# A change to a kernel

A Trainium2 kernel in raw Bass. Each change is traced through the code before it is run; then its result is given, and at the end why.

## The inputs

From the reference program:

~~~python
kernel_name = 'mk_adj_ffn_d1_adj_r2_1f863c'
_drawn_inputs = setup_inputs
def setup_inputs(seed: int=0):
    np.random.seed(seed)
    _w = jnp.asarray
    def _rec_inputs():
        import jax
        import jax.numpy as jnp
        _gk = jax.random.key(seed)
        x = -0.0002928 + 1 * jax.random.normal(jax.random.fold_in(_gk, 1), (32, 256, 256), jnp.float32)
        _a = jax.random.bernoulli(jax.random.fold_in(_gk, 2), 0.0625, (256, 256))
        adj = _a.astype(jnp.int32)
        return (x, adj)
    x, adj = _rec_inputs()
    def _L0_gnn_setup():
        import jax, jax.numpy as jnp
        import numpy as np
        D_MODEL = 256
        NUM_HEADS = 8
        D_HEAD = D_MODEL // NUM_HEADS
        B, N = (4, 1024)
        key = jax.random.key(seed)
        ks = jax.random.split(key, 10)
        s = 1.0 / np.sqrt(D_MODEL)
        inp = {'h': jax.random.normal(ks[0], (B, N, D_MODEL), dtype=jnp.float32), 'adj': jax.random.randint(ks[1], (N, N), 0, 2, dtype=jnp.int32), 'Wq': jax.random.uniform(ks[2], (D_MODEL, D_MODEL), jnp.float32, -s, s), 'bq': jax.random.uniform(ks[3], (D_MODEL,), jnp.float32, -s, s), 'Wk': jax.random.uniform(ks[4], (D_MODEL, D_MODEL), jnp.float32, -s, s), 'bk': jax.random.uniform(ks[5], (D_MODEL,), jnp.float32, -s, s), 'Wv': jax.random.uniform(ks[6], (D_MODEL, D_MODEL), jnp.float32, -s, s), 'bv': jax.random.uniform(ks[7], (D_MODEL,), jnp.float32, -s, s), 'Wo': jax.random.uniform(ks[8], (D_MODEL, D_MODEL), jnp.float32, -s, s), 'bo': jax.random.uniform(ks[9], (D_MODEL,), jnp.float32, -s, s)}
        return inp
    _L0_gnn_all = _L0_gnn_setup()
    _L0_gnn_in = {k: v for k, v in _L0_gnn_all.items() if k in ('Wq', 'bq', 'Wk', 'bk', 'Wv', 'bv', 'Wo', 'bo')}
    del _L0_gnn_all
    def _L0_ffn_setup():
        import jax, jax.numpy as jnp
        import numpy as np
        NEXPERTS = 16
        key = jax.random.key(seed)
        k1, k2, k3, k4 = jax.random.split(key, 4)
        B, S, D = (4, 1024, 256)
        E, Sets, F = (16, 4, 32)
        scale = 0.02
        return {'x': jax.random.normal(k1, (B, S, D), dtype=jnp.float32), 'controller': jax.random.normal(k2, (D, E, Sets), dtype=jnp.float32) * scale, 'f1': jax.random.normal(k3, (D, E, Sets, F), dtype=jnp.float32) * scale, 'f2': jax.random.normal(k4, (E, Sets, F, D), dtype=jnp.float32) * scale}
    _L0_ffn_all = _L0_ffn_setup()
    _L0_ffn_in = {k: v for k, v in _L0_ffn_all.items() if k in ('controller', 'f1', 'f2')}
    del _L0_ffn_all
    return {'x': x, 'adj': adj, 'L0_gnn_Wq': _L0_gnn_in['Wq'], 'L0_gnn_bq': _L0_gnn_in['bq'], 'L0_gnn_Wk': _L0_gnn_in['Wk'], 'L0_gnn_bk': _L0_gnn_in['bk'], 'L0_gnn_Wv': _L0_gnn_in['Wv'], 'L0_gnn_bv': _L0_gnn_in['bv'], 'L0_gnn_Wo': _L0_gnn_in['Wo'], 'L0_gnn_bo': _L0_gnn_in['bo'], 'L0_ffn_controller': _L0_ffn_in['controller'], 'L0_ffn_f1': _L0_ffn_in['f1'], 'L0_ffn_f2': _L0_ffn_in['f2']}
def setup_inputs(seed=0):
    import zlib
    import numpy as np
    out = dict(_drawn_inputs(seed))
    spreads = {}
    factors = {'L0_gnn_bq': 28.886, 'L0_gnn_bk': 64.0, 'L0_gnn_bv': 2.804}
    for name, (base, spread) in spreads.items():
        noise = np.random.default_rng([zlib.crc32(name.encode()), seed]).standard_normal(out[name].shape)
        drawn = base * np.exp(spread * noise) if base else spread * noise
        out[name] = jnp.asarray(drawn.astype(out[name].dtype))
    for name, factor in factors.items():
        out[name] = (out[name] * factor).astype(out[name].dtype)
    return out
~~~

## The kernel

This version passes the check below. Parts that the changes do not touch are left out, as marked.

~~~python
from contextlib import ExitStack
import numpy as np
import concourse.bass as bass
from concourse import mybir
F32 = mybir.dt.float32
F32R = mybir.dt.float32r
BF16 = mybir.dt.bfloat16
I32 = mybir.dt.int32
ALU = mybir.AluOpType
ACT = mybir.ActivationFunctionType
AX = mybir.AxisListType
P = 128
HEADS = 8
# ... lines 14 to 17 left out
def gnn_moe_kernel(nc, x, adj, Wq, bq, Wk, bk, Wv, bv, Wo, bo, controller, f1, f2, out):
    B, N, D = x.shape
    DH = D // HEADS
    KT = D // P
    QT = N // P
    G = HEADS * DH // P
    HPG = P // DH
    PAIRS = HEADS // 2
    SCALE = float(1.0 / np.sqrt(DH))
    TILES = B * N // P
# ... lines 28 to 33 left out
    GPT = P // T
    CG = CT * GPT
# ... lines 36 to 43 left out
    assert D == 2 * P and N == 2 * P and DH == 32 and ES == 64 and F == 32 and CG == P and B % 4 == 0
    scratch = nc.dram_tensor("scratch", (CHUNKS * CG, ES * D), F32, kind="Internal").ap()
    def by_group(c, q):
        rows = slice(c * CG, c * CG + CG) if isinstance(c, int) else bass.ds(c * CG, CG)
        return scratch[rows, 4 * q * D:4 * (q + 1) * D]
    def by_expert(c, tile):
        first = c * CG + GPT * tile
        rows = slice(first, first + GPT) if isinstance(c, int) else bass.ds(first, GPT)
# ... lines 52 to 54 left out
    with ExitStack() as ctx:
        def sb(name, shape, dt=F32):
            return ctx.enter_context(nc.sbuf_tensor(name, shape, dt))
        def sem(name):
            return ctx.enter_context(nc.semaphore(name))
# ... lines 60 to 68 left out
        mvr = sb("mvr", [P, QT, 2])
# ... lines 70 to 78 left out
        sums = sb("sums", [P, HEADS, QT])
        rsum = sb("rsum", [P, HEADS, QT])
        nanv = sb("nanv", [P, 2, QT])
# ... lines 82 to 89 left out
        PTs = place("PTs", [P, HEADS, QT * N])
# ... lines 91 to 94 left out
        rexp = place("rexp", [P, QT, D])
# ... lines 96 to 129 left out
        M = (bank[7], bank[3])
# ... lines 131 to 134 left out
        x_in = [sem("x_in0"), sem("x_in1")]
        consts = sem("consts")
        zeroed = sem("zeroed")
        setup_dve = sem("setup_dve")
        wt_ready = sem("wt_ready")
        wt_saved = sem("wt_saved")
        dve_chain = sem("dve_chain")
        act_chain = sem("act_chain")
        ln_done = sem("ln_done")
        bo_added = sem("bo_added")
        bias_ready, bias_done = sem("bias_ready"), sem("bias_done")
        root_done = sem("root_done")
        last_in = [sem(f"last_in{i}") for i in range(CT // 2)]
        hT_ready, hT_saved = sem("hT_ready"), sem("hT_saved")
        q_ready, q_saved = sem("q_ready"), sem("q_saved")
        k_ready, k_saved = sem("k_ready"), sem("k_saved")
        q_high, k_high = sem("q_high"), sem("k_high")
        stacked = [[sem("stacked00"), sem("stacked01")], [sem("stacked10"), sem("stacked11")]]
        v_ready, v_saved = sem("v_ready"), sem("v_saved")
        s_ready = sem("s_ready")
        max_done = sem("max_done")
        exp_done = sem("exp_done")
        pt_ready = sem("pt_ready")
# ... lines 158 to 164 stand in the diff
        res_done = sem("res_done")
        h2_done = sem("h2_done")
        h2T_ready, h2T_saved = sem("h2T_ready"), sem("h2T_saved")
        log_ready, perm_done = sem("log_ready"), sem("perm_done")
        pbt_ready = sem("pbt_ready")
        perm_saved = sem("perm_saved")
        sel_ready = sem("sel_ready")
        sel_dve, sel_act = sem("sel_dve"), sem("sel_act")
        in_ready = sem("in_ready")
        in_dve, in_act = sem("in_dve"), sem("in_act")
        f2_ready = sem("f2_ready")
        st_dve, st_act = sem("st_dve"), sem("st_act")
        moved = [sem(f"moved{i}") for i in range(SLOTS)]
        gathered = [sem(f"gathered{i}") for i in range(SLOTS)]
        sc_ready = sem("sc_ready")
        fin_done = sem("fin_done")
        out_done = sem("out_done")
        block = ctx.enter_context(nc.Block())
        def in_loop(n):
            return not isinstance(n, int)
        def batches(eng, body):
            body(0, 0, False)
            body(1, 1, False)
            with eng.Fori(1, B // 2 - 2) as i:
                for par in range(2):
                    body(i * 2 + par, par, False)
            for b in range(B - 4, B):
                body(b, b % 2, b == B - 1)
        def xbatch(v, b):
            return v[:, b * QT:b * QT + QT, :] if isinstance(b, int) else v[:, bass.ds(b * QT, QT), :]
        def xtile(i):
            return X1[:, i, :] if isinstance(i, int) else X1[:, bass.ds(i, 1), :].rearrange("p o d -> p (o d)")
        def prev(b):
            return b - 1
        def s_bank(n):
            return S[n % 3]
        def copy_selected(copy, tile, hf):
            first = GPT * tile + 4 * hf
            return copy(XS[:, :, :, first:first + 4].rearrange("p k e (j two) -> p k e j two", two=2),
# ... lines 204 to 228 left out
        def _(sp):
            def load_x(b, par):
                if in_loop(b) or (b - par) * 8 > 0:
                    sp.wait_ge(x_in[par], (b - par) * 8)
                sp.dma_start(xbatch(X1, b), xbatch(xt, b)).then_inc(x_in[par], 16)
            def stack_parts(b, par):
                sp.wait_ge(q_saved, b + 1)
                sp.wait_ge(k_saved, b + 1)
                for j in range(HPG):
                    for r in range(4):
                        if not (isinstance(b, int) and b == 0 and j < 2 and r > 1):
# ... lines 240 to 246 left out
            with sp.Fori(1, B // 2 - 2) as i:
# ... lines 248 to 252 left out
            for b in range(B - 4, B):
# ... lines 254 to 295 left out
        def _(pool):
            nc.gpsimd.memset(ident[:, :], 0.0).then_inc(consts, 1)
            pool.wait_ge(consts, 1)
            nc.gpsimd.affine_select(out=ident[:, :], in_=ident[:, :], compare_op=ALU.not_equal, fill=1.0, base=0,
                                    pattern=[[-1, P]], channel_multiplier=1).then_inc(consts, 1)
            for r in range(2):
                nc.gpsimd.memset(permT[r][:, :], 0.0).then_inc(zeroed, 1)
            values = np.linspace(0.0, 1e-6, T).astype(np.float32)
            for t in range(T):
                nc.gpsimd.memset(tie[:, 0, t:t + 1], float(values[t])).then_inc(zeroed, 1)
            pool.wait_ge(bias_done, 1)
            def add_bo(b, par, last):
                pool.wait_ge(ln_done, b + 1)
                xb = xbatch(X1, b)
                nc.gpsimd.tensor_tensor(xb, xb, bob[:, :, :], ALU.add).then_inc(bo_added, 1)
            def clear(r):
                nc.gpsimd.memset(permT[r][:, :], 0.0).then_inc(zeroed, 1)
            def norm_unit(n):
                if n >= NORMS:
                    pool.wait_ge(sel_ready, (n - NORMS + 1) * UT)
                if n == CHUNKS * UNITS - UNITS // 2:
                    pool.wait_ge(late_root, 1)
                for t in range(UT):
                    tile = n * UT + t
# ... lines 320 to 333 stand in the diff
            pool.wait_ge(max_done, B * 8)
            clear(3)
            pool.wait_ge(bo_added, B)
            clear(4)
            pool.wait_ge(rbc_ready, B)
            norm_unit(3)
            pool.wait_ge(wo_ready, B)
            clear(5)
            pool.wait_ge(onorm_done, B)
            clear(6)
            for n in range(4, CHUNKS * UNITS):
                norm_unit(n)
        @block.tensor
        def _(pe):
            pe.wait_ge(consts, 2)
            def keep_busy(times):
                for _ in range(times):
                    nc.tensor.matmul(bank[5][:, 0:P], ident[:, :], ident[:, :], start=True, stop=True)
            keep_busy(16)
            for w in range(4):
                pe.wait_ge(w_in[w], 16)
                for ob in range(KT):
# ... lines 356 to 366 left out
            def h_transpose(b):
                pe.wait_ge(ln_done, b + 1)
                if in_loop(b) or b > 0:
                    pe.wait_ge(v_saved, b)
                for t in range(QT):
                    for k in range(KT):
                        last = nc.tensor.transpose(M[0][:, k * N + t * P:k * N + t * P + P],
# ... lines 374 to 381 left out
            def q_project(b):
                pe.wait_ge(hT_saved, b + 1)
                if isinstance(b, int) and b < 3:
                    if in_loop(b) or b > 0:
                        pe.wait_ge(q_saved, b)
                else:
                    if in_loop(b) or b - 2 > 0:
                        pe.wait_ge(res_done, b - 2)
                project(0, M[1], q_ready)
            def k_project(b):
                pe.wait_ge(hT_saved, b + 1)
                project(1, M[0], k_ready)
            def v_project(b):
                pe.wait_ge(k_saved, b + 1)
                for t in range(QT):
                    for k in range(KT):
                        last = nc.tensor.matmul(M[0][:, t * D:t * D + D], hT[:, k, t * P:t * P + P], WT[:, 2, k, :],
                                                start=(k == 0), stop=(k == KT - 1))
                last.then_inc(v_ready, 1)
            def scores(b, par, n):
                pr, t = divmod(n, 2)
                if pr < 2 and t == 0:
                    pe.wait_ge(stacked[par][pr], 128 * (b // 2 + 1) if isinstance(b, int) else (b - par) * 64 + 128)
                before = n - 3 if n > 2 else (-2, -1, -3)[n]
                if in_loop(b) or b * 8 + before + 1 > 0:
                    pe.wait_ge(max_done, b * 8 + before + 1)
                for h in range(2):
                    g, j = divmod(2 * pr + h, HPG)
                    last = nc.tensor.matmul(s_bank(n)[:, h * N:h * N + N],
                                            stack[:, par, j, 0, g * N + t * P:g * N + t * P + P],
                                            stack[:, par, j, 1, g * N:g * N + N], start=True, stop=True)
                last.then_inc(s_ready, 1)
            def p_transpose(b, h):
                pr = h // 2
                if h % 2 == 0:
                    pe.wait_ge(exp_done, b * 8 + 2 * pr + 2)
                if in_loop(b) or b * 4 + pr > 0:
                    pe.wait_ge((pt_dve, pt_act)[h % 2], b * 4 + pr)
                for k in range(QT):
                    for t in range(QT):
                        last = nc.tensor.transpose(PTb[h % 2][:, k * N + t * P:k * N + t * P + P],
                                                   Ps[:, pr % 2, t, h % 2, k * P:k * P + P], ident[:, :])
                last.then_inc(pt_ready, 1)
            def pv(b, par, g):
                pe.wait_ge(pt_dve, b * 4 + 2 * g + 2)
                pe.wait_ge(pt_act, b * 4 + 2 * g + 2)
                if g == 0:
                    if in_loop(b) or b > 0:
                        pe.wait_ge(onorm_done, b)
                    pe.wait_ge(v_saved, b + 1)
                for k in range(QT):
                    for j in range(HPG):
                        h = g * HPG + j
                        last = nc.tensor.matmul(Ob[32 * j:32 * j + 32, g * N:g * N + N],
                                                Vs[:, par, k, h * DH:h * DH + DH], PTs[:, h, k * N:k * N + N],
                                                start=(k == 0), stop=(k == QT - 1))
                last.then_inc(pv_ready, 1)
            def r_transpose(b, last):
                pe.wait_ge(rexp_done, b + 1)
                if not last:
                    pe.wait_ge(q_saved, b + 3)
                else:
                    if in_loop(b) or b > 0:
                        pe.wait_ge(res_done, b)
                for g in range(G):
                    for t in range(QT):
                        last = nc.tensor.transpose(M[1][:, g * N + t * P:g * N + t * P + P],
                                                   rexp[:, t, g * P:g * P + P], ident[:, :])
                last.then_inc(rbc_ready, 1)
            def o_project(b):
                pe.wait_ge(onorm_done, b + 1)
                pe.wait_ge(rbc_saved, b + 1)
                for t in range(QT):
                    for g in range(G):
                        last = nc.tensor.matmul(M[1][:, t * D:t * D + D], OT[:, g, t * P:t * P + P], WT[:, 3, g, :],
# ... lines 457 to 473 left out
                        last = nc.tensor.matmul(into[r, 0:UT * P // 2], ctl[:, k, :], own,
                                                start=(k == 0), stop=(k == KT - 1))
                last.then_inc(log_ready, 1)
            def one_hot_transpose(n, into=bank[2]):
                pe.wait_ge(perm_done, n + 1)
                for t in range(UT):
                    last = nc.tensor.transpose(into[:, t * P:t * P + P],
                                               permT[region(n)][:, t * P:t * P + P], ident[:, :])
                last.then_inc(pbt_ready, 1)
            h_transpose(0)
            pe.wait_ge(wt_saved, 4)
            q_project(0)
            k_project(0)
            v_project(0)
            bias_product()
            h_transpose(1)
            pe.wait_ge(bias_done, 1)
            def batch(b, par, last):
                first = isinstance(b, int) and b == 0
                late = isinstance(b, int) and b >= B - 2
                scores(b, par, 0)
                if last:
# ... lines 496 to 533 stand in the diff
                    unit_transpose(1, (M[0], M[1]))
                pv(b, par, 0)
                p_transpose(b, 5)
            batches(pe, batch)
            p_transpose(B - 1, 6)
            p_transpose(B - 1, 7)
            logits(1, M[0])
            pv(B - 1, 1, 1)
            r_transpose(B - 1, True)
            o_project(B - 1)
            pe.wait_ge(onorm_done, B)
            pe.wait_ge(perm_done, AHEAD)
            def select(n, t):
                tile = n * UT + t
                if t == 0:
                    pe.wait_ge(perm_saved, n + 1)
                if tile > 0:
                    pe.wait_ge(sel_dve, tile)
                    pe.wait_ge(sel_act, tile)
                if t == 0 and n > 0 and n % UNITS == 0:
                    pe.wait_ge(st_dve, n // UNITS * QUADS)
                    pe.wait_ge(st_act, n // UNITS * QUADS)
                for k in range(KT):
# ... lines 557 to 561 left out
            def expand(c, q):
                if q > 1:
                    per, before = relu_half(q - 2)
                    pe.wait_ge((in_act, in_dve)[q % 2], c * per + before + 1)
# ... lines 566 to 571 left out
            def contract(c, q):
                n = c * QUADS + q
                per, before = relu_half(q)
                pe.wait_ge((in_act, in_dve)[q % 2], c * per + before + 1)
# ... lines 576 to 612 left out
            def unit(c, u):
# ... lines 614 to 619 left out
                if n + 1 < CHUNKS * UNITS:
                    one_hot_transpose(n + 1)
# ... lines 622 to 652 left out
        def _(act):
# ... lines 654 to 659 left out
            act.dma_start(bob[:, :, :], bo.partition_broadcast(P).unsqueeze(1).broadcast_to([P, 2, D])).then_inc(bo_in, 16)
# ... lines 661 to 664 left out
                act.wait_ge(h2T_ready, n + 1)
                for k in range(KT):
                    last = nc.scalar.copy(h2T[:, k, :], ks[k][:, :])
                last.then_inc(h2T_saved, 1)
            def save_one_hot(n, src=bank[2]):
                act.wait_ge(pbt_ready, n + 1)
                nc.scalar.copy(permR[:, n % 2, :], src[:, :]).then_inc(perm_saved, 1)
            def save_hT(b):
                act.wait_ge(hT_ready, b + 1)
                nc.scalar.copy(hT[:, :, :], M[0][:, :]).then_inc(hT_saved, 1)
            def apply_norm(b, par):
                c = QT * par
                act.wait_ge(root_done, b + 1)
                if in_loop(b) or b > 0:
                    act.wait_ge(hT_ready, b)
                for t in range(QT):
                    last = nc.scalar.activation(hn[:, t, :], xtile(b * QT + t), ACT.Identity,
                                                bias=shift[:, c + t:c + t + 1], scale=root[:, 1, c + t:c + t + 1])
                last.then_inc(ln_done, 1)
            def save_v(b, par):
                act.wait_ge(v_ready, b + 1)
                if in_loop(b) or b > 1:
                    act.wait_ge(pv_ready, 2 * b - 2)
# ... lines 688 to 694 stand in the diff
                for g in range(G):
                    last = nc.scalar.activation(parts[:, par, 2 * which, g, :], M[1 - which][:, g * N:g * N + N], ACT.Identity,
                                                bias=bias[:, g:g + 1])
                last.then_inc(done, 1)
            def save_q(b, par):
                save_high(b, par, 0, q_ready, bqs, q_high)
            def save_k(b, par):
                save_high(b, par, 1, k_ready, bks, k_high)
            def exps(b, n):
# ... lines 704 to 710 stand in the diff
                                                ACT.Exp, bias=nmax[:, pr % 2, t, h:h + 1], scale=-1.0,
                                                accum_out=sums[:, 2 * pr + h, t:t + 1])
                last.then_inc(exp_done, 1)
            def save_pt(b, h):
                act.wait_ge(pt_ready, b * 8 + h + 1)
                if in_loop(b) or 2 * b + h // 4 - 1 > 0:
                    act.wait_ge(pv_ready, 2 * b + h // 4 - 1)
                nc.scalar.copy(PTs[:, h, :], PTb[h % 2][:, :]).then_inc(pt_act, 1)
            def save_rbc(b):
                act.wait_ge(rbc_ready, b + 1)
                nc.scalar.copy(rbc[:, :, :], M[1][:, :]).then_inc(rbc_saved, 1)
            save_weight(0)
            save_weight(1)
            apply_norm(0, 0)
            save_weight(2)
            act.wait_ge(b_in, 16 * 3)
            nc.scalar.mul(bqs[:, :], bqs[:, :], -SCALE).then_inc(act_chain, 1)
            save_weight(3)
            act.wait_ge(act_chain, 1)
            save_hT(0)
            save_q(0, 0)
            save_k(0, 0)
            act.wait_ge(q_saved, 1)
            act.wait_ge(k_saved, 1)
            for j in range(2):
                for r in (2, 3):
                    act.dma_start(*stack_rows(0, j, r)).then_inc(stacked[0][0], 16)
            save_v(0, 0)
            apply_norm(1, 1)
            save_hT(1)
            def batch(b, par, last):
                first = isinstance(b, int) and b == 0
                late = isinstance(b, int) and b >= B - 2
                if not late:
                    apply_norm(b + 2, par)
# ... lines 746 to 769 stand in the diff
                if last:
                    save_h2T(1, (M[0], M[1]))
                exps(b, 7)
                save_pt(b, 5)
            batches(act, batch)
            save_pt(B - 1, 7)
            save_rbc(B - 1)
            def save_selected(c, u, t):
                act.wait_ge(sel_ready, c * CT + u * UT + t + 1)
                copy_selected(nc.scalar.copy, u * UT + t, 1).then_inc(sel_act, 1)
            def unit(c, u):
                n = c * UNITS + u
                ahead = n + AHEAD < CHUNKS * UNITS
                if ahead:
                    save_h2T(n + AHEAD)
                save_selected(c, u, 0)
                if n + 1 < CHUNKS * UNITS:
                    save_one_hot(n + 1)
                save_selected(c, u, 1)
                save_selected(c, u, 2)
                save_selected(c, u, 3)
            def experts(c):
# ... lines 792 to 810 left out
        def _(dve):
# ... lines 812 to 816 left out
            def mark(ins):
                chain[1] += 1
                ins.then_inc(dve_chain, 1)
            def chain_wait():
                dve.wait_ge(dve_chain, chain[0] + chain[1])
            def root_step(i, variance, buffer):
# ... lines 823 to 825 left out
                if i == 1:
                    return nc.vector.tensor_scalar(Y.bitcast(I32), X.bitcast(I32), -0.5, float(0x5f3759df),
                                                   ALU.mult, ALU.add)
                if i % 3 == 2:
                    return nc.vector.scalar_tensor_tensor(A, Y, -0.5, Y, ALU.mult, ALU.mult)
                if i % 3 == 0:
                    return nc.vector.tensor_tensor(C, A, X, ALU.mult)
                return nc.vector.scalar_tensor_tensor(Y, C, 1.5, Y, ALU.add, ALU.mult)
            ROOT_STEPS = 11
            def roots_step(i, tiles, done):
                chain_wait()
# ... lines 837 to 839 left out
                else:
                    mark(ins)
            def sums_of(b):
                for half in range(2):
                    dve.wait_ge(x_in[half], (b // 2) * 16 + 16 if isinstance(b, int) else b * 8 + 16)
                mark(nc.vector.memset(newt[:, :], 0.0))
                for t in range(2 * QT):
                    last = nc.vector.bn_stats(stats[:, t, :], xtile(b * QT + t))
                mark(last)
            def mean_variance(dst, tiles):
                chain_wait()
                nc.vector.memset(newt[:, :], 0.0)
                for t in range(tiles):
                    last = nc.vector.bn_aggr(dst[:, t, :], stats[:, t, :])
                mark(last)
            def step(i, b):
                chain_wait()
                if i == 1:
                    if in_loop(b) or b > 0:
                        dve.wait_ge(ln_done, b)
                if i < ROOT_STEPS:
                    mark(root_step(i, mv[:, :, 1], root))
                else:
                    nc.vector.scalar_tensor_tensor(shift[:, :], mv[:, :, 0], -1.0, root[:, 1, :], ALU.mult, ALU.mult)\
                        .then_inc(root_done, 2)
            def save_low(b, par, which, g):
                if g == 0:
                    dve.wait_ge((q_high, k_high)[which], b + 1)
                low = nc.vector.scalar_tensor_tensor(parts[:, par, 2 * which + 1, g, :], M[1 - which][:, g * N:g * N + N],
                                                     (bqs, bks)[which][:, g:g + 1],
                                                     parts[:, par, 2 * which, g, :].bitcast(F32), ALU.add, ALU.subtract)
                if g == G - 1:
                    low.then_inc((q_saved, k_saved)[which], 1)
            def maximum(b, n, between=None):
                pr, t = divmod(n, 2)
                if t == 0:
                    if in_loop(b) or b * 8 + (2 * pr - 2) > 0:
                        dve.wait_ge(pt_ready, b * 8 + (2 * pr - 2))
                dve.wait_ge(s_ready, b * 8 + n + 1)
                nc.vector.memset(gate[:, n:n + 1], 0.0)
                for h in range(2):
                    last = nc.vector.tensor_tensor_reduce(
                        out=Ps[:, pr % 2, t, h, :], in0=s_bank(n)[:, h * N:h * N + N], in1=masks[:, t, :],
                        scale=1.0, scalar=HIGHEST, op0=ALU.add, op1=ALU.min, accum_out=nmax[:, pr % 2, t, h:h + 1])
                    if h == 0 and between is not None:
                        between()
                last.then_inc(max_done, 1)
            def save_pt(b, h):
                dve.wait_ge(pt_ready, b * 8 + h + 1)
# ... lines 889 to 904 stand in the diff
                nc.vector.tensor_tensor(OT[:, :, :], Ob[:, :].rearrange("p (g q) -> p g q", g=G), rbc[:, :, :],
                                        ALU.mult)\
                    .then_inc(onorm_done, 1)
            def residual(b):
                dve.wait_ge(wo_ready, b + 1)
                dve.wait_ge(bo_added, b + 1)
                xb = xbatch(X1, b)
                nc.vector.tensor_tensor(xb, xb, M[1][:, :].rearrange("p (t d) -> p t d", t=QT), ALU.add)\
                    .then_inc(res_done, 1)
            def sums_of_result(b, between=None):
                dve.wait_ge(res_done, b + 1)
                nc.vector.memset(newt[:, :], 0.0)
                for t in range(QT):
                    last = nc.vector.bn_stats(stats[:, t, :], xtile(b * QT + t))
                    if t == 0 and between is not None:
                        between()
                mark(last)
            def keep_statistics(b):
                chain_wait()
                tiles = slice(b * QT, b * QT + QT) if isinstance(b, int) else bass.ds(b * QT, QT)
                nc.vector.tensor_copy(mv2[:, tiles, :], mvr[:, :, :])
            def tied_logits(n, src=bank[2]):
                dve.wait_ge(log_ready, n + 1)
                mark(nc.vector.tensor_tensor(LT[:, :].rearrange("p (g t) -> p g t", t=T),
                                             src[:, 0:UT * P // 2].rearrange("p (g t) -> p g t", t=T),
                                             tie[:, :, :].broadcast_to([P, UT * GPT // 2, T]), ALU.add))
            def group_maximum():
                chain_wait()
                mark(nc.vector.tensor_reduce(gmax[:, :], LT[:, :].rearrange("p (g t) -> p g t", t=T), AX.X, ALU.max))
            def one_hot(n):
                chain_wait()
                if n < REGIONS:
                    dve.wait_ge(zeroed, T + (2, 2, 3, 4, 5, 6, 7)[n])
                if n >= REGIONS:
                    dve.wait_ge(sc_ready, (n - REGIONS + 1) * (CT // 2) // UNITS)
                for half in range(2):
                    r = slice(64 * half, 64 * half + 64)
                    own = permT[region(n)][r, :].rearrange("p (c two t) -> p c two t", two=2, t=T)[:, :, half, :]
                    last = nc.vector.tensor_tensor(own, LT[r, :].rearrange("p (g t) -> p g t", t=T),
                                                   gmax[r, :].unsqueeze(2).broadcast_to([64, UT * 4, T]), ALU.is_equal)
                last.then_inc(perm_done, 1)
            sums_of(0)
            mean_variance(mv, 2 * QT)
            for i in range(ROOT_STEPS + 1):
                step(i, 0)
            dve.wait_ge(adj_in, 16)
            link(nc.vector.tensor_scalar(adjf, adjs, 0, None, ALU.not_equal))
            link(nc.vector.tensor_reduce(nanv[:, 0, :], adjf, AX.X, ALU.max))
            link(nc.vector.reciprocal(nanv[:, 1, :], nanv[:, 0, :]))
            link(nc.vector.tensor_tensor(nanv[:, 1, :], nanv[:, 1, :], nanv[:, 0, :], ALU.mult))
            link(nc.vector.tensor_scalar(masks[:, :, :], adjf, 0.0, MASKED, ALU.is_equal, ALU.mult))
            dve.wait_ge(b_in, 16 * 3)
            nc.vector.tensor_copy(bvx, bvs[:, :].unsqueeze(2).broadcast_to([P, KT, P])).then_inc(setup_dve, 1)
            for which in range(2):
                for g in range(G):
                    save_low(0, 0, which, g)
            dve.wait_ge(bias_ready, 1)
            dve.wait_ge(bo_in, 16)
            nc.vector.tensor_tensor(bob[:, :, :], bob[:, :, :],
                                    bank[4][:, 0:D].unsqueeze(1).broadcast_to([P, 2, D]), ALU.add).then_inc(bias_done, 1)
            sums_of(2)
            mean_variance(mv, 2 * QT)
            for i in range(ROOT_STEPS + 1):
# ... lines 968 to 974 stand in the diff
                first = isinstance(b, int) and b == 0
                ahead = par == 1 and (in_loop(b) or b + 4 < B)
                def norm_step(i):
                    if ahead:
                        step(i, b + 3)
                    elif isinstance(b, int) and b == B - 3 and i < ROOT_STEPS:
                        roots_step(i, slice(0, (B - 4) * QT), early_root)
                if isinstance(b, int) and b > B - 4:
                    chain[0], chain[1] = chain[0] + chain[1], 0
                else:
                    chain[0], chain[1] = (before if first else
                                          (b - par) * (PAIR // 2) + (before - BACK + 1 + par * BACK)), 0
                if ahead:
                    sums_of(b + 3)
# ... lines 989 to 1034 stand in the diff
            tied_logits(1, M[0])
            group_maximum()
            normalise(B - 1)
            one_hot(1)
            residual(B - 1)
            sums_of_result(B - 1)
            mean_variance(mvr, QT)
            keep_statistics(B - 1)
            mark(nc.vector.memset(rsum[:, :, :], 0.0))
            def save_selected(c, u, t):
                dve.wait_ge(sel_ready, c * CT + u * UT + t + 1)
                copy_selected(nc.vector.tensor_copy, u * UT + t, 0).then_inc(sel_dve, 1)
            def late_root_steps(c, u, t):
                if c == 0 and u * UT + t < ROOT_STEPS:
                    roots_step(u * UT + t, slice((B - 4) * QT, TILES), late_root)
            def finish(c, s):
                n = c * (CT // 2) + s
                dve.wait_ge(sc_ready, n + 1)
                xb = X1[:, 2 * n:2 * n + 2, :]
                product = out_bank(s) if c == CHUNKS - 1 else bank[3]
                nc.vector.tensor_tensor(xb, xb, product[:, :].rearrange("p (t d) -> p t d", t=2), ALU.add)\
                    .then_inc(fin_done, 1)
            def unit(c, u):
# ... lines 1058 to 1066 left out
                if ahead:
                    tied_logits(n + AHEAD)
# ... lines 1069 to 1072 left out
                if ahead:
                    group_maximum()
                save_selected(c, u, 3)
                late_root_steps(c, u, 3)
                if ahead:
                    one_hot(n + AHEAD)
# ... lines 1079 to 1118 left out
~~~

## The check

Each version is built for the chip and then run in the instruction-level simulator with its race detector on. The run must end, and the outputs must be finite and agree with the reference within bounds. A version can fail by a data race, a semaphore race, a deadlock, NaN or inf, wrong values, a read of memory that it has not written, or a refusal by the build. The simulator fills memory that was never written with NaN and refuses most reads of bytes that still belong to an earlier tile.

## Change 1, to the kernel above

~~~diff
--- before.py
+++ after.py
@@ -158,7 +158,7 @@
         pt_dve = sem("pt_dve")
         pt_act = sem("pt_act")
         pv_ready = sem("pv_ready")
-        rexp_done = sem("rexp_done")
+        rsum_done, rexp_done = sem("rsum_done"), sem("rexp_done")
         rbc_ready, rbc_saved = sem("rbc_ready"), sem("rbc_saved")
         onorm_done = sem("onorm_done")
         wo_ready = sem("wo_ready")
@@ -320,14 +320,26 @@
                     last = nc.gpsimd.tensor_scalar(h2[n % NORMS][:, t, :], xtile(tile), mv2[:, tile, 0:1],
                                                    roots[:, 1, tile:tile + 1], ALU.subtract, ALU.mult)
                 last.then_inc(h2_done, 1)
+            def spread_reciprocals(b):
+                pool.wait_ge(rsum_done, b + 1)
+                if in_loop(b) or b > 0:
+                    pool.wait_ge(rbc_ready, b)
+                nc.gpsimd.tensor_tensor(rexp[:, :, :].rearrange("p t (h d) -> p t h d", h=HEADS),
+                                        rsum[:, :, :].rearrange("p h t -> p t h").unsqueeze(3)
+                                        .broadcast_to([P, QT, HEADS, DH]),
+                                        nanv[:, 1, :].unsqueeze(2).unsqueeze(3).broadcast_to([P, QT, HEADS, DH]),
+                                        ALU.mult).then_inc(rexp_done, 1)
             def batch(b, par, last):
                 add_bo(b, par, last)
-                if isinstance(b, int) and b == B - 2:
+                if in_loop(b) or b > 1:
+                    spread_reciprocals(b - 2)
+                if last:
                     pool.wait_ge(early_root, 1)
                     norm_unit(0)
                     norm_unit(1)
-                if last:
+                    spread_reciprocals(B - 2)
                     norm_unit(2)
+                    spread_reciprocals(B - 1)
             batches(pool, batch)
             pool.wait_ge(hT_ready, B)
             clear(2)
@@ -496,38 +508,38 @@
                     pe.wait_ge(res_done, b - 1)
                     unit_transpose(0, (M[0], M[1]))
                 if not last:
+                    q_project(b + 1)
                     k_project(b + 1)
-                    q_project(b + 1)
                 scores(b, par, 1)
+                scores(b, par, 2)
                 if not first:
                     p_transpose(prev(b), 6)
                     p_transpose(prev(b), 7)
-                scores(b, par, 2)
-                scores(b, par, 3)
                 if last:
                     pe.wait_ge(ctl_in, 16)
                     logits(0, M[0])
+                if not first:
+                    r_transpose(prev(b), last)
+                scores(b, par, 3)
                 if not last:
                     v_project(b + 1)
                 scores(b, par, 4)
                 scores(b, par, 5)
-                if not first:
-                    r_transpose(prev(b), last)
                 p_transpose(b, 0)
                 p_transpose(b, 1)
+                if last:
+                    one_hot_transpose(0, M[0])
                 if not first:
                     pv(prev(b), 1 - par, 1)
                 p_transpose(b, 2)
                 p_transpose(b, 3)
-                if last:
-                    one_hot_transpose(0, M[0])
                 scores(b, par, 6)
-                scores(b, par, 7)
                 if not first:
                     o_project(prev(b))
-                p_transpose(b, 4)
+                scores(b, par, 7)
                 if not late:
                     h_transpose(b + 2)
+                p_transpose(b, 4)
                 if last:
                     pe.wait_ge(perm_saved, 1)
                     pe.wait_ge(res_done, b)
@@ -688,7 +700,7 @@
                 nc.scalar.copy(Vs[:, par, :, :], M[0][:, :].rearrange("p (t d) -> p t d", t=QT)).then_inc(v_saved, 1)
             def save_high(b, par, which, ready, bias, done):
                 act.wait_ge(ready, b + 1)
-                if which == 1 or isinstance(b, int) and b == 0:
+                if which == 0 or isinstance(b, int) and b == 0:
                     for h in range(2):
                         if in_loop(b) or b > 1:
                             act.wait_ge(stacked[par][h], 128 * (b // 2) if isinstance(b, int) else (b - par) * 64)
@@ -704,7 +716,7 @@
                 pr, t = divmod(n, 2)
                 if n == 0:
                     if in_loop(b) or b > 0:
-                        act.wait_ge(rexp_done, b)
+                        act.wait_ge(rsum_done, b)
                 act.wait_ge(max_done, b * 8 + n + 1)
                 for h in range(2):
                     last = nc.scalar.activation(Ps[:, pr % 2, t, h, :], Ps[:, pr % 2, t, h, :],
@@ -746,24 +758,23 @@
                 if last:
                     save_h2T(0, (M[0], M[1]))
                 if not last:
+                    save_q(b + 1, 1 - par)
                     save_k(b + 1, 1 - par)
-                    save_q(b + 1, 1 - par)
                 exps(b, 0)
                 if not first:
                     save_pt(prev(b), 7)
+                    save_rbc(prev(b))
                 exps(b, 1)
                 exps(b, 2)
-                if not first:
-                    save_rbc(prev(b))
                 exps(b, 3)
                 save_pt(b, 1)
-                exps(b, 4)
                 if not last:
                     save_v(b + 1, 1 - par)
-                exps(b, 5)
-                save_pt(b, 3)
                 if last:
                     save_one_hot(0, M[0])
+                exps(b, 4)
+                save_pt(b, 3)
+                exps(b, 5)
                 exps(b, 6)
                 if not late:
                     save_hT(b + 2)
@@ -889,16 +900,11 @@
                 if in_loop(b) or 2 * b + h // 4 - 1 > 0:
                     dve.wait_ge(pv_ready, 2 * b + h // 4 - 1)
                 nc.vector.tensor_copy(PTs[:, h, :], PTb[h % 2][:, :]).then_inc(pt_dve, 1)
-            def reciprocals(b, between):
+            def reciprocals(b):
                 dve.wait_ge(exp_done, b * 8 + 8)
-                mark(nc.vector.reciprocal(rsum[:, :, :], sums[:, :, :]))
-                between()
-                chain_wait()
-                for t in range(QT):
-                    last = nc.vector.tensor_scalar(
-                        rexp[:, t, :].rearrange("p (h d) -> p h d", h=HEADS),
-                        rsum[:, :, t:t + 1].broadcast_to([P, HEADS, DH]), nanv[:, 1, t:t + 1], None, ALU.mult)
-                last.then_inc(rexp_done, 1)
+                if in_loop(b) or b > 0:
+                    dve.wait_ge(rexp_done, b)
+                nc.vector.reciprocal(rsum[:, :, :], sums[:, :, :]).then_inc(rsum_done, 1)
             def normalise(b):
                 dve.wait_ge(rbc_saved, b + 1)
                 dve.wait_ge(pv_ready, 2 * b + 2)
@@ -968,7 +974,7 @@
                 step(i, 2)
             before = chain[1]
             FRONT = 3 + ROOT_STEPS
-            BACK = 3
+            BACK = 2
             PAIR = FRONT + 2 * BACK
             assert PAIR % 2 == 0
             def batch(b, par, last):
@@ -989,46 +995,45 @@
                     mean_variance(mv, 2 * QT)
                 maximum(b, 0)
                 if not last:
+                    save_low(b + 1, 1 - par, 0, 0)
+                    save_low(b + 1, 1 - par, 0, 1)
                     save_low(b + 1, 1 - par, 1, 0)
                     save_low(b + 1, 1 - par, 1, 1)
                 maximum(b, 1)
                 maximum(b, 2)
-                if not last:
-                    save_low(b + 1, 1 - par, 0, 0)
-                    save_low(b + 1, 1 - par, 0, 1)
                 if not first:
                     save_pt(prev(b), 6)
+                if last:
+                    tied_logits(0, M[0])
                 maximum(b, 3)
                 if last:
-                    tied_logits(0, M[0])
+                    group_maximum()
                 save_pt(b, 0)
                 if last:
-                    group_maximum()
+                    one_hot(0)
                 maximum(b, 4)
-                if last:
-                    one_hot(0)
                 if not first:
                     normalise(prev(b))
-                maximum(b, 5)
                 norm_step(0)
-                maximum(b, 6, lambda: norm_step(1))
-                norm_step(2)
                 save_pt(b, 2)
+                norm_step(1)
+                maximum(b, 5, lambda: norm_step(2))
                 norm_step(3)
-                maximum(b, 7, lambda: norm_step(4))
+                maximum(b, 6, lambda: norm_step(4))
                 norm_step(5)
                 if not first:
                     residual(prev(b))
                 norm_step(6)
+                maximum(b, 7, lambda: norm_step(7))
+                norm_step(8)
+                if not first:
+                    sums_of_result(prev(b), lambda: norm_step(9))
+                    mean_variance(mvr, QT)
+                    norm_step(10)
+                    keep_statistics(prev(b))
+                norm_step(11)
                 save_pt(b, 4)
-                norm_step(7)
-                if not first:
-                    sums_of_result(prev(b), lambda: norm_step(8))
-                    mean_variance(mvr, QT)
-                    norm_step(9)
-                    keep_statistics(prev(b))
-                norm_step(10)
-                reciprocals(b, lambda: norm_step(11))
+                reciprocals(b)
             batches(dve, batch)
             chain[0], chain[1] = chain[0] + chain[1], 0
             save_pt(B - 1, 6)
~~~

### Trace

1. The hunks in order:
 - Semaphores: `rsum_done` is added beside `rexp_done`.
 - Pool: `spread_reciprocals` (reads rsum, nanv; writes rexp). It runs for `b - 2` in batch `b > 1`; in the last batch norm_unit(0..2) are mixed with spreads B-2 and B-1.
 - PE: q_project goes before k_project; p_transpose 6/7, r_transpose, one_hot_transpose and h_transpose move (banks M[0], M[1], PTb).
 - ACT: the `stacked` waits move from `which == 1` to `which == 0`; exps(b, 0) waits on rsum_done; save_q, save_rbc, save_v and save_one_hot move.
 - DVE: reciprocals writes only rsum, without `mark`; BACK goes from 3 to 2; the batch body is reordered.

2. Names and operands of the spread. With B = 32, D = 256, QT = 2, HEADS = 8, DH = 32, the output rexp is [128, 2, 8, 32], rsum permuted and broadcast is the same, and nanv[:, 1, :] with two unsqueezes is the same. Every operand has at most three free dims, and all lie in SBUF. nanv is written by the setup `link` instructions, before any call of `reciprocals`, and Pool reads it after `rsum_done`.

3. Does the spread race on rsum or rexp? reciprocals(b) waits `rexp_done, b`, so spread b-1 has read rsum. Spread b waits `rsum_done, b + 1` and `rbc_ready, b`, so transpose b-1 has read rexp. The final rsum memset follows normalise(B-1), which waits `rbc_saved, B`, itself behind rexp_done B. `sums` is guarded by exps(b, 0) waiting `rsum_done, b`. These uses are ordered.

4. Does Pool hold back PE? r_transpose(0), in PE batch 1, needs rexp_done 1. Pool gives it in its batch 2 after add_bo(2), which needs ln_done 3, from apply_norm(2) in ACT batch 0. In a middle trip, b = 10, transpose 9 needs spread 9 behind add_bo(11) with ln_done 12, from ACT batch 9. In the last batch spread 30 follows norm units 0 and 1, which need early_root from DVE batch 29. No cycle appears in these three.

5. M[1] and M[0]. q_project(b+1) for b = 10 waits res_done 9, so residual 8 has read o_project(8). r_transpose(9) waits q_saved 12, so q of batch 11 has been read. k_project writes M[0] after hT_saved; v_project waits k_saved. In the last batch M[0] goes unit_transpose, logits, one_hot_transpose behind perm_done 1, then unit_transpose(1) behind perm_saved 1. The printed waits cover each reuse; the body of logits is left out.

6. The `stacked` waits. save_q is now first to overwrite parts[par], and it takes both waits. save_low follows q_high or k_high, and ACT issues save_k after save_q. The parts reuse is covered.

7. Moved ACT waits. save_v(b+1) waits pv_ready 2b, given by pv(prev, 1), which needs pt_act 4b (save_pt(prev, 7), earlier on ACT) and p_transposes 0 and 1 (exps 0 and 1, earlier). save_rbc(prev) needs r_transpose, which needs maximum(b, 0) and save_low only, not exps 1. Both can be met.

8. DVE chain arithmetic. `chain_wait` waits dve_chain at `chain[0] + chain[1]`, and `mark` adds one to both the semaphore and chain[1]. A pair of full batches now makes: sums_of 2, mean_variance 1, steps 0 to 10 eleven, so FRONT = 14; sums_of_result 1 and mean_variance 1, so BACK = 2 per batch. PAIR = 18, which is even. The per-pair rate agrees.

9. Does the offset agree as well? It is `(b - par) * (PAIR // 2) + (before - BACK + 1 + par * BACK)`, not altered by the diff. In the old code batch 0 marked once, in reciprocals: `sums_of_result` and `mean_variance(mvr, QT)` sit under `if not first`, and ahead is false at par 0. The old base at b = 1 was before - 3 + 1 + 3 = before + 1, which matches that one mark.

10. The new batch 0. reciprocals ends in `.then_inc(rsum_done, 1)` without mark. maximum, save_low and save_pt do not mark; norm_step(i) at b = 0 does neither branch. So batch 0 makes zero marks, and dve_chain stands at `before` on entering batch 1.

11. The new base at b = 1, par = 1: before - 2 + 1 + 2 = before + 1, one more than the real count. ahead is true, since 1 + 4 < 32. sums_of(4) marks twice: the semaphore can reach before + 2 and chain[1] = 2. mean_variance begins with `chain_wait()`, for before + 1 + 2 = before + 3. The next increment of dve_chain on this path is the mark at the end of mean_variance, behind that wait on the same queue.

12. Could another increment fill the gap? In the printed lines dve_chain is incremented in `mark`, on DVE. The body of `link` is left out, but its printed calls are in DVE setup, before `before = chain[1]`, and the old count balances exactly at batch 1. For a middle trip, b = 2: formula before + 17, real before + 14 + 2 = before + 16; the same surplus of one persists.

13. DVE stops in batch 1 before maximum(1, 0). s_bank reuse then stops PE at scores(1, 3) at the latest, ACT stops at exps(1, 0) on max_done 9, and Pool stops later. The buffer orders in steps 3 to 7 closed, the riskiest being Pool's read of rsum. The count fault holds on every schedule, so the forecast is a hang in the second batch.

Verdict before the run: it deadlocks (chance of passing: 3 in 100).

### Result

The version deadlocked.

~~~text
DeadlockException: Deadlock detected!
simulate(): machine quiescent with 58 timeline(s) still parked — deadlock:
  core 0 I-1035: parked on SemWait { wait: SyncWait { sync_type: semaphore, id: 136, ant_name: Some("q_saved"), wait_mode: sem_ge_imm, wait_value: Some(3), wait_reg: None }, receive_overhead_ns: 29 }
  core 0 I-169: parked on SemWait { wait: SyncWait { sync_type: semaphore, id: 136, ant_name: Some("q_saved"), wait_mode: sem_ge_reg, wait_value: None, wait_reg: Some("SP_tmp_166") }, receive_overhead_ns: 0 }
~~~

## Trying a fix

Steps 9 to 12 found this fault: `q_saved` stays below 3 because DVE parks in batch 1 before its `save_low` calls. The `+ 1` stood for batch 0's mark in `reciprocals`, now gone, so the base has to drop it. Restoring a mark would undo the change.

~~~diff
--- before.py
+++ after.py
@@ -990,5 +990,5 @@
                 else:
                     chain[0], chain[1] = (before if first else
-                                          (b - par) * (PAIR // 2) + (before - BACK + 1 + par * BACK)), 0
+                                          (b - par) * (PAIR // 2) + (before - BACK + par * BACK)), 0
                 if ahead:
                     sums_of(b + 3)
~~~

The base becomes before, before + 16 and before + 18 at batches 1, 2 and 3, equal to the real marks; at batch 28 both give before + 250. The lost mark also ordered `keep_statistics(27)` before the root steps of batch 29, but `normalise(28)` waits on a chain that starts at `reciprocals(28)`, which follows it. A second fault in the reordered queues or left-out bodies remains possible, though none shows. Chance of passing: 85 in 100.

The patched version passed the check.

The run confirms the offset: the patched version passed, though it was not run on a chip. The patch cures the fault, adds no wait and gives up no overlap or part of the change. "Restoring a mark would undo the change" is too strong: a mark on a separate Vector instruction in batch 0 would also supply the count and leave the spread on Pool. No run tested each moved line alone.

## Why change 1 failed

A wait for a count above every value that its semaphore can reach never ends. That follows from the code, and the Trainium skill's "Debugging Trainium Hangs" lists unsatisfiable semaphore waits as a cause of hangs. Before the change, the mark in `reciprocals`, which batch 0 also ran, kept the asked and the real count equal. A chip would hang too; not run.

The trace in hindsight. The forecast before the change was right, and by the real cause. Steps 9 to 11 decided it.

Step 7 is false in "needs maximum(b, 0) and save_low only". `r_transpose` also waits `rexp_done, b + 1`, and in the last batch it waits `res_done, b`, with b its own argument, in place of `q_saved`.

Step 13 names the wrong wait in "s_bank reuse then stops PE", though its bound, "at the latest", holds. PE parks earlier, on `q_saved` in `r_transpose(0, False)`, which the new order puts before `scores(b, par, 3)`.

Step 12 rested on the left-out body of `link`. The patched version, which alters only the offset, settles that doubt, and with it the orders of steps 3 to 7 as far as the check tests them.

To carry over. When a change adds an increment to a counted semaphore chain or removes one from it, recount both the per-iteration rate and the starting offset, taking the first iteration by itself where guarded parts are skipped.
